# A change to a kernel

A Trainium2 kernel in raw Bass. Each change is traced through the code before it is run; then its result is given, and at the end why.

## The inputs

The reference program's inputs, by name, type and shape:

~~~text
x: float32 [100000, 64]
src: int32 [50000]
dst: int32 [50000]
edge_attr_16: float32 [50000, 16]
L0_gnn_W_l: float32 [64, 64]
L0_gnn_b_l: float32 [64]
L0_gnn_W_r: float32 [64, 64]
L0_gnn_b_r: float32 [64]
L0_gnn_W_e: float32 [16, 64]
L0_gnn_att: float32 [4, 16]
L0_gnn_bias: float32 [64]
L0_gnn_gamma: float32 [64]
L0_gnn_beta: float32 [64]
L1_gnn_W: float32 [64, 64]
L1_gnn_b: float32 [64]
~~~

## The kernel

This version passes the check below. Parts that the changes do not touch are left out, as marked.

~~~python
from contextlib import ExitStack
import concourse.bass as bass
from concourse import mybir
F32 = mybir.dt.float32
I32 = mybir.dt.int32
U32 = mybir.dt.uint32
ALU = mybir.AluOpType
ACT = mybir.ActivationFunctionType
AX_X = mybir.AxisListType.X
P = 128
N = 100000
E = 50000
D = 64
ED = 16
H = 4
C = D // H
TILES = 49
BLOCKS = -(-E // (P * TILES))
EP = BLOCKS * P * TILES
GROUP = 7
GROUPS = TILES // GROUP
ALLT = BLOCKS * TILES
CNT = D
DEN = D + 1
REC = D + 1 + H
ROW = D + 1
ROWS = 24
DVE_ROWS = 4
CHUNK = P * ROWS
CHUNKS = -(-N // CHUNK)
ZROWS = -(-N // (P * BLOCKS * GROUPS))
NT = P * ZROWS * BLOCKS * GROUPS
# ... lines 33 to 38 left out
def build(nc, x, src, dst, ea, W_l, b_l, W_r, b_r, W_e, att, bias, gamma, beta, W2, b2, agg, x1t, out):
    ctx = ExitStack()
    with ctx:
        def sb(name, shape, dt=F32):
            return ctx.enter_context(nc.sbuf_tensor(name, shape, dt))
        def psum(name, shape):
            return ctx.enter_context(nc.psum_tensor(name, shape, F32))
        def sem(name):
            return ctx.enter_context(nc.semaphore(name))
        waits_passed = sem("waits_passed")
        def wait_alone(eng, signal, count):
            eng.wait_ge(signal, count)
            eng.sem_inc(waits_passed, 1)
        rec_flat = sb("rec", [P, ALLT * REC])
        rec = rec_flat[:, :].rearrange("p (t c) -> p t c", c=REC)
        src_i = sb("src_i", [P, ALLT + TILES], I32)
        row_i = sb("row_i", [P, ALLT], I32)
# ... lines 56 to 58 left out
        pen = sb("pen", [P, 2, TILES])
        is_end = sb("is_end", [P, ALLT])
        dis_dst = sb("dis_dst", [P, ALLT])
        idx_stage = [sb(f"idx_stage{s}", [P, 2 * GROUP], I32) for s in range(GROUPS)]
        ident = sb("ident", [P, P])
        ones = sb("ones", [1, P])
        eps = sb("eps", [P, 1])
# ... lines 66 to 73 stand in the diff
        b2_b = sb("b2_b", [P, D])
        bn_b = sb("bn_b", [P, D])
        b_rows = sb("b_rows", [1, 512])
# ... lines 77 to 89 left out
        statd = sb("statd", [P, ROWS, 6])
        nw = [sb(f"nw{s}", [P, 8, ROWS]) for s in range(2)]
        work = sb("work", [P, 8 * ROWS * ROW + 3 * ROWS * D])
        def pieces(sizes, at=0):
# ... lines 94 to 99 left out
        xd, ad, od, hd, sT = dense[0:4], dense[4:6], dense[6:8], dense[8:10], dense[10]
        vecs, bn, bn_ab = (sT[0:1, a * D:b * D].rearrange("p (j c) -> p j c", c=D) for a, b in ((0, 3), (3, 11), (11, 13)))
# ... lines 102 to 106 left out
        block_in = work[0:1, 3 * ALLT:3 * ALLT + CHUNKS * BLOCKS].rearrange("p (m k) -> p m k", k=BLOCKS)
# ... lines 108 to 118 left out
        ps_t = psum("ps_t", [P, 1536])
        ps_z = psum("ps_z", [P, 1536])
        ps_e = psum("ps_e", [P, 512])
        ps_c = psum("ps_c", [P, 512])
        ps_o = [ps_t[0:1, 1024:1024 + D], ps_z[0:1, 1024:1024 + D]]
        def t3(ap, c):
            return ap.rearrange("p (t c) -> p t c", c=c)
        def rows_of(ap):
            return t3(ap, ROW)[:, :, 0:D]
        def over_c(ap, n):
            return ap.unsqueeze(len(ap.shape)).to_broadcast(list(ap.shape) + [n])
        def over_r(ap, n):
            return ap.unsqueeze(1).to_broadcast([ap.shape[0], n] + list(ap.shape[1:]))
# ... lines 132 to 135 left out
        chunks_known = sem("chunks_known")
        agg_zeroed = sem("agg_zeroed")
        with nc.Block() as block:
            @block.sync
            def _(sp):
                def per_edge(ap):
                    return ap.rearrange("(k p t) -> p k t", p=P, t=TILES)
                def tile3(t):
                    return t[:, 0:ALLT].rearrange("p (k t) -> p k t", t=TILES)
                sp.dma_start(tile3(dst_i), per_edge(dst[1:1 + EP])).then_inc(edges_in, 16)
                sp.dma_start(tile3(prev_i), per_edge(dst[0:EP])).then_inc(edges_in, 16)
# ... lines 147 to 153 stand in the diff
                act.wait_ge(cleared, 4)
                act.dma_start(w_h[0:D, 0:D], W_l).then_inc(weights_in, 16)
# ... lines 156 to 160 left out
                for j in range(GROUP):
                    act.dma_start(w_ea[k0:k0 + 1, j * 2 * D:j * 2 * D + D], b_l.unsqueeze(0)).then_inc(weights_in, 16)
                    act.dma_start(w_ea[k0:k0 + 1, j * 2 * D + D:(j + 1) * 2 * D], b_l.unsqueeze(0)).then_inc(weights_in, 16)
                    act.dma_start(w_ea[k0 + 1:k0 + 2, j * 2 * D + D:(j + 1) * 2 * D], b_r.unsqueeze(0)).then_inc(weights_in, 16)
                act.dma_start(w_2[0:D, 0:D], W2).then_inc(weights_in, 16)
                act.dma_start(w_2[D:2 * D, D:2 * D], W2).then_inc(weights_in, 16)
# ... lines 167 to 169 left out
            @block.gpsimd
            def _(pool):
                pool.memset(ident[:, :], 0.0).then_inc(ident_zero, 1)
# ... lines 173 to 182 stand in the diff
                dve.memset(zero, 0.0).then_inc(cleared, 1)
                dve.memset(w_h[:, :], 0.0).then_inc(cleared, 1)
                dve.memset(w_ea[:, :], 0.0).then_inc(cleared, 1)
                dve.memset(w_2[:, :], 0.0).then_inc(cleared, 1)
                dve.memset(ones[:, :], 1.0)
                dve.memset(eps[:, :], LN_EPS)
                dve.memset(stat_sum[:, :], 0.0)
                dve.memset(run_m[:, :], -BIG)
                dve.memset(run_v[:, :], 0.0)
                for s in range(2):
                    dve.memset(ea_in[s][:, GROUP * ED:GROUP * ED + 2], 1.0)
                dve.memset(src_i[:, ALLT:ALLT + TILES], 0)
                dve.memset(dstg_i[:, ALLT:ALLT + TILES], 0)
                dve.wait_ge(edges_in, 80)
# ... lines 197 to 204 stand in the diff
                dve.drain()
# ... lines 206 to 212 stand in the diff
            return k * (GROUPS - GROUPS // 2) + g // 2 if g % 2 == 0 else k * (GROUPS // 2) + g // 2
        def norm_sums(dve, st, out, n):
            half = D // 2
            dve.tensor_tensor(out[:, 0, 0:n], st[:, 0:n, 1], st[:, 0:n, 4], ALU.add)
            dve.tensor_tensor(out[:, 1, 0:n], st[:, 0:n, 1], st[:, 0:n, 4], ALU.subtract)
            dve.tensor_tensor(out[:, 6, 0:n], st[:, 0:n, 2], st[:, 0:n, 5], ALU.add)
            dve.drain()
            dve.tensor_tensor(out[:, 1, 0:n], out[:, 1, 0:n], out[:, 1, 0:n], ALU.mult)
            dve.drain()
            return dve.scalar_tensor_tensor(out=out[:, 2, 0:n], in0=out[:, 1, 0:n], scalar=half / 2.0,
                                            in1=out[:, 6, 0:n], op0=ALU.mult, op1=ALU.add)
# ... lines 224 to 250 left out
        sum_rows_t = sem("sum_rows_t")
        sum_run = sem("sum_run")
# ... lines 253 to 258 stand in the diff
                for g in range(1, GROUPS):
                    group(k, g)
                before(k, last)
                if not last:
                    group(k + 1, 0)
                finish_block(k)
            group(0, 0)
# ... lines 266 to 271 stand in the diff
                ea_r = ea.rearrange("(k p t) c -> k p (t c)", p=P, t=TILES)
                with sp.Fori(0, BLOCKS) as k:
                    for g in range(GROUPS):
                        s, use = g % 2, slot_use(k, g)
                        sp.wait_ge(ea_turned[s], use + 1)
                        sp.dma_start(ea_in[s][:, 0:GROUP * ED],
                                     ea_r[bass.ds(k, 1), :, g * GROUP * ED:(g + 1) * GROUP * ED]
# ... lines 279 to 285 stand in the diff
                    for g in range(GROUPS):
                        s = g
                        wait_alone(pool, idx_staged, k * GROUPS + (g + 1))
                        wait_alone(pool, xg_free[g], k + 1)
                        for t in range(GROUP):
                            for side in range(2):
                                a = (2 * t + side) * D
                                i = side * GROUP + t
                                pool.indirect_dma_start(
# ... lines 295 to 300 stand in the diff
                    s, n = g, k * GROUPS + (g + 1)
                    act.wait_ge(var_ready, n)
                    act.activation(small[g][:, 3, :], small[g][:, 2, :], ACT.Sqrt, bias=eps[:, :],
                                   scale=1.0 / D).then_inc(std_ready, 1)
                    act.wait_ge(scale_ready, n)
                    act.wait_ge(hT_psum, n)
                    for r in range(2 * GROUP):
                        last = act.activation(hn[:, r * D:(r + 1) * D], xg[s][:, r * D:(r + 1) * D], ACT.Relu,
                                              bias=small[g][:, 5, r:r + 1], scale=small[g][:, 4, r:r + 1])
                    last.then_inc(h_ready, 1)
# ... lines 311 to 318 left out
                def take_turned(k, g):
                    s, use, n = g % 2, slot_use(k, g), k * GROUPS + (g + 1)
                    act.wait_ge(ea_turned[s], use + 2)
                    act.activation(ea_t[:, :], ps_e[0:GROUP * ED + 2, 0:P], ACT.Copy).then_inc(ea_t_ready, 1)
                    act.wait_ge(hT_psum, n + 1)
                    act.activation(hT, ps_t[:, 0:GROUP * P], ACT.Copy).then_inc(hT_ready, 1)
# ... lines 325 to 327 left out
                        take_z(k, g - 1)
                    take_turned(k, g)
# ... lines 330 to 338 stand in the diff
                    pe.sem_inc(ea_turned[s], 1)
                pe.sem_inc(hT_psum, 1)
                pe.sem_inc(stats_psum, 1)
                def group(k, g):
                    s, use, n = g % 2, slot_use(k, g), k * GROUPS + (g + 1)
                    pe.wait_ge(ea_landed[s], (use + 1) * 16)
                    pe.transpose(ps_e[0:GROUP * ED + 2, 0:P], ea_in[s][:, :], ident[:, :]).then_inc(ea_turned[s], 1)
                    pe.wait_ge(h_ready, n)
                    for t in range(GROUP):
                        last = pe.transpose(ps_t[:, t * P:(t + 1) * P], hn[:, t * P:(t + 1) * P], ident[:, :])
                    last.then_inc(hT_psum, 1)
# ... lines 350 to 359 left out
                def finish_block(k):
                    wait_alone(pe, max_rows, k + 1)
                    for j in range(2):
                        last = pe.transpose(ps_c[0:H, j * P:(j + 1) * P], pm[:, j, :], ident[:, :])
# ... lines 364 to 367 left out
                    for j in range(2):
                        last = pe.transpose(ps_c[0:REC, j * P:(j + 1) * P], pk[:, j, :], ident[:, :])
                    last.then_inc(sum_rows_t, 1)
                    wait_alone(pe, sum_run, k + 1)
                    pe.transpose(ps_e[:, 0:REC], run_v[:, 0:P], ident[0:REC, 0:REC]).then_inc(sum_carry, 1)
                    pe.wait_ge(o_squared, k + 1)
                    for j in range(2):
                        for t in range(TILES):
                            rhs = rec[:, bass.ds(k * TILES + t, 1), 0:D].rearrange("p t c -> p (t c)") if j == 0 else \
                                wide[:, t * D:(t + 1) * D]
                            last = pe.matmul(ps_o[j], end_blk[:, t:t + 1], rhs,
# ... lines 379 to 384 stand in the diff
                    a = k * TILES + g * GROUP
                    dve.tensor_copy(idx_stage[g][:, 0:GROUP], src_i[:, bass.ds(a, GROUP)])
                    dve.tensor_copy(idx_stage[g][:, GROUP:2 * GROUP], dstg_i[:, bass.ds(a, GROUP)]).then_inc(idx_staged, 1)
                def layer_norm(k, g):
# ... lines 389 to 394 left out
                    norm_sums(dve, stats, small[g], 2 * GROUP).then_inc(var_ready, 1)
# ... lines 396 to 432 left out
                def finish_block(k):
# ... lines 434 to 478 left out
                    last = ffac[:, :, TILES - 1]
# ... lines 480 to 485 left out
                    scan_over_partitions(dve, row_v, run_v, REC, ALU.mult, ALU.add, ps_c).then_inc(sum_run, 1)
# ... lines 487 to 490 left out
                    dve.tensor_tensor(w4, over_c(ffac_t[:, :, :], C),
                                      over_r(carry[:, 0:D].rearrange("p (h c) -> p h c", h=H), TILES), ALU.mult)
                    dve.tensor_tensor(wide_d[:, :, :], ffac_t[:, :, :], over_r(carry[:, DEN:DEN + H], TILES), ALU.mult)
# ... lines 494 to 499 stand in the diff
                    dve.drain()
# ... lines 501 to 660 stand in the diff
                dve.tensor_tensor(sq_m, mean, mean, ALU.mult)
                dve.drain()
                dve.scalar_tensor_tensor(out=var, in0=stat_sum[:, D:2 * D], scalar=1.0 / N, in1=sq_m,
                                         op0=ALU.mult, op1=ALU.subtract).then_inc(bn_var, 1)
                dve.wait_ge(bn_std, 1)
                dve.wait_ge(vecs_in, 48)
# ... lines 667 to 673 left out
                dve.tensor_tensor(bn[:, 7, :], bn[:, 6, :], bn_ab[:, 0, :], ALU.mult)
                dve.drain()
                dve.tensor_tensor(bn_ab[:, 1, :], bn[:, 7, :], vecs[:, 2, :], ALU.add).then_inc(bn_row, 1)
# ... lines 677 to 696 stand in the diff
                    dve.drain()
                    dve.tensor_scalar(t.bitcast(I32), v.bitcast(I32), 1, None, ALU.arith_shift_right)
# ... lines 699 to 701 left out
                    for _ in range(3):
                        dve.scalar_tensor_tensor(out=t, in0=y, scalar=-0.5, in1=y, op0=ALU.mult, op1=ALU.mult)
                        dve.drain()
                        dve.tensor_tensor(t, t, v, ALU.mult)
                        dve.drain()
                        dve.scalar_tensor_tensor(out=y, in0=t, scalar=1.5, in1=y, op0=ALU.add, op1=ALU.mult)
# ... lines 708 to 718 stand in the diff
                    dve.drain().then_inc(q["sums_free"][s], 1)
                def add_x(chunk):
                    m, s, u, s4, _ = chunk
                    dve.wait_ge(x1_gelu, m + 1)
                    dve.tensor_tensor(rows_of(od[s]), t3(xd[s4][:, 0:ROWS * D], D), rows_of(od[s]), ALU.add)
                    dve.drain().then_inc(q["made"][s], 1)
                    dve.drain().then_inc(q["free"][s4], 1)
                def step(at):
                    if at(0):
                        sums(at(0))
                        scale_shift(at(0))
# ... lines 730 to 736 stand in the diff
                    dve.sem_inc(q["sums_free"][s], 1)
                over_chunks(dve, step)
        idx2_staged = sem("idx2_staged")
        gathered2 = [sem(f"gathered2_{s}") for s in range(GROUPS)]
        x1g_free = [sem(f"x1g_free{s}") for s in range(GROUPS)]
# ... lines 742 to 745 left out
        rows2 = sem("rows2")
# ... lines 747 to 753 stand in the diff
                    for g in range(GROUPS):
                        s = g
                        wait_alone(pool, idx2_staged, k * GROUPS + (g + 1))
                        wait_alone(pool, x1g_free[g], k + 1)
                        for t in range(GROUP):
                            pool.indirect_dma_start(
# ... lines 760 to 765 stand in the diff
                    for g in range(GROUPS):
                        s, n = g, k * GROUPS + (g + 1)
                        act.wait_ge(var2_ready, n)
                        act.activation(small[g][:, 3, 0:GROUP], small[g][:, 2, 0:GROUP], ACT.Sqrt, bias=eps[:, :],
                                       scale=1.0 / D).then_inc(std2_ready, 1)
                        wait_alone(act, scale2_ready, n)
                        for r in range(GROUP):
                            last = act.activation(rec[:, bass.ds(k * TILES + (g * GROUP + r), 1), 0:D]
                                                  .rearrange("p t c -> p (t c)"), xg[s][:, r * ROW:r * ROW + D], ACT.Relu,
# ... lines 775 to 780 stand in the diff
                    wait_alone(pe, rows2, k + 1)
                    for j in range(2):
                        last = pe.transpose(ps_c[0:D, j * P:(j + 1) * P], pk[:, j, 0:D], ident[:, :])
# ... lines 784 to 789 stand in the diff
                for g in range(GROUPS):
                    dve.sem_inc(x1g_free[g], 1)
                    dve.tensor_copy(idx_stage[g][:, 0:GROUP], src_i[:, g * GROUP:(g + 1) * GROUP]).then_inc(idx2_staged, 1)
                with dve.Fori(0, BLOCKS) as k:
                    blk = bass.ds(k * TILES, TILES)
                    for g in range(GROUPS):
# ... lines 796 to 804 left out
                        rstd, scale, shift = small[g][:, 6, 0:GROUP], small[g][:, 4, 0:GROUP], small[g][:, 5, 0:GROUP]
# ... lines 806 to 821 left out
                    scan_over_partitions(dve, row_v, run_v, D, ALU.mult, ALU.add, ps_c).then_inc(run2, 1)
# ... lines 823 to 825 left out
                    w3 = t3(wide, D)
                    dve.tensor_tensor(w3, over_c(first[:, blk], D), over_r(carry[:, 0:D], TILES), ALU.mult)
                    dve.drain()
# ... lines 829 to 896 stand in the diff
                    row_stats(dve, xd[s4], ROW, s).then_inc(out_var, 1)
                def scale_shift(chunk):
                    m, s, u, s4, u4 = chunk
                    dis, rstd, inv_deg = t3(xd[s4], ROW)[:, :, D], nw[s][:, 6, 0:ROWS], nw[s][:, 7, 0:ROWS]
                    scale, shift = nw[s][:, 4, 0:ROWS], nw[s][:, 5, 0:ROWS]
                    dve.tensor_tensor(inv_deg, dis, dis, ALU.mult)
                    dve.wait_ge(out_std, m + 1)
# ... lines 904 to 932 left out
                def step(at):
                    if at(0):
                        sums(at(0))
                        scale_shift(at(0))
                    if at(1):
                        add_sum(at(1))
                    if at(2):
                        finish(at(2))
                    if at(1):
                        add_bias(at(1))
                for s in range(4):
                    dve.sem_inc(f["free"][s], 1)
                for s in range(2):
                    dve.sem_inc(f["sums_free"][s], 1)
# ... lines 947 to 962 left out
    agg = nc.dram_tensor("agg", (NT, ROW), F32, kind="Internal").ap()
    x1t = nc.dram_tensor("x1t", (N, ROW), F32, kind="Internal").ap()
# ... lines 965 to 968 left out
~~~

## The check

Each version is built for the chip and then run in the instruction-level simulator with its race detector on. The run must end, and the outputs must be finite and agree with the reference within bounds. A version can fail by a data race, a semaphore race, a deadlock, NaN or inf, wrong values, a read of memory that it has not written, or a refusal by the build. The simulator fills memory that was never written with NaN and refuses most reads of bytes that still belong to an earlier tile. The race detector takes semaphore waits and drains, with what follows from them, as order. Queue order serves between TensorE's matmuls and transposes, except in the row-tile case below; on another engine it does not order a compute instruction's write after an earlier compute instruction's read, whatever the distance. It also counts as data races, when nothing orders them, two engines on one PSUM bank and 32-partition quadrant, reads included; two matmuls from different row tiles of one tiling mode into one bank and quadrant; and two Pool instructions in which different Q7 cores both read or both write the same 16 partitions, the cores being counted from each operand's start partition. A wait on an engine's compute instruction covers its earlier compute instructions. Most reads of SBUF or PSUM bytes last written under another tensor's name are refused, padding included.

## Change 1, to the kernel above

~~~diff
--- before.py
+++ after.py
@@ -66,8 +66,8 @@
         w_h = sb("w_h", [P, 2 * D])
         w_ea = sb("w_ea", [GROUP * ED + 2, GROUP * 2 * D])
         w_2 = sb("w_2", [P, 2 * D])
-        block_last = sb("block_last", [1, BLOCKS], I32)
-        chunk_first = sb("chunk_first", [1, CHUNKS], I32)
+        block_first = sb("block_first", [1, BLOCKS], I32)
+        chunk_last = sb("chunk_last", [1, CHUNKS], I32)
         blocks_f = sb("blocks_f", [1, CHUNKS])
         blocks_needed = sb("blocks_needed", [1, CHUNKS], I32)
         att_b = sb("att_b", [P, D])
@@ -147,7 +147,7 @@
                 sp.dma_start(tile3(next_i), per_edge(dst[2:2 + EP])).then_inc(edges_in, 16)
                 sp.dma_start(tile3(src_i), per_edge(src)).then_inc(edges_in, 16)
                 every = dst[1:1 + EP].rearrange("(k r) -> k r", r=P * TILES)
-                sp.dma_start(block_last[:, :], every[:, P * TILES - 1:P * TILES].rearrange("k o -> o k"),
+                sp.dma_start(block_first[:, :], every[:, 0:1].rearrange("k o -> o k"),
                              allow_slow_non_contiguous=True).then_inc(edges_in, 16)
             @block.scalar
             def _(act):
@@ -173,10 +173,10 @@
                 pool.wait_ge(ident_zero, 1)
                 pool.affine_select(out=ident[:, :], in_=ident[:, :], compare_op=ALU.not_equal, fill=1.0,
                                    base=0, pattern=[[-1, P]], channel_multiplier=1).then_inc(ident_zero, 1)
-                pool.iota(chunk_first[:, :], pattern=[[-CHUNK, CHUNKS]], base=(CHUNKS - 1) * CHUNK,
+                pool.iota(chunk_last[:, :], pattern=[[CHUNK, CHUNKS]], base=CHUNK - 1,
                           channel_multiplier=0).then_inc(chunks_known, 1)
                 pool.wait_ge(chunks_known, 1)
-                pool.memset(chunk_first[:, 0:1], N - CHUNK).then_inc(chunks_known, 1)
+                pool.memset(chunk_last[:, CHUNKS - 1:CHUNKS], N - 1).then_inc(chunks_known, 1)
                 pool.wait_ge(ident_zero, 2)
             @block.vector
             def _(dve):
@@ -197,8 +197,8 @@
                 dve.wait_ge(chunks_known, 2)
                 dve.tensor_tensor(same[:, :], dst_i[:, :], prev_i[:, :], ALU.is_equal)
                 dve.tensor_tensor(is_end[:, :], dst_i[:, :], next_i[:, :], ALU.not_equal)
-                dve.tensor_tensor(block_in, over_r(block_last[:, :], CHUNKS),
-                                  over_c(chunk_first[:, :], BLOCKS), ALU.is_ge)
+                dve.tensor_tensor(block_in, over_r(block_first[:, :], CHUNKS),
+                                  over_c(chunk_last[:, :], BLOCKS), ALU.is_le)
                 before = t3(prev_i[:, :], TILES)[:, :, 0]
                 dve.tensor_tensor(t3(first[:, :], TILES), t3(dst_i[:, :], TILES), over_c(before, TILES), ALU.is_equal)
                 dve.tensor_scalar(dstg_i[:, 0:ALLT], dst_i[:, :], float(N - 1), None, ALU.min)
@@ -206,7 +206,7 @@
                 dve.reduce_sum(blocks_f[:, :], block_in, AX_X)
                 dve.tensor_scalar(dis_dst[:, :], is_end[:, :], -SKIP, SKIP, ALU.mult, ALU.add)
                 dve.drain()
-                dve.tensor_copy(blocks_needed[:, :], blocks_f[:, :])
+                dve.tensor_scalar(blocks_needed[:, :], blocks_f[:, :], 1.0, None, ALU.max)
                 dve.tensor_tensor(row_i[:, :], dst_i[:, :], dis_dst[:, :], ALU.add)
                 dve.drain()
         def slot_use(k, g):
@@ -253,6 +253,10 @@
         sum_carry = sem("sum_carry")
         o_ready = sem("o_ready")
         o_squared = sem("o_squared")
+        degree_ready = sem("degree_ready")
+        degree_std = sem("degree_std")
+        o_blocks_made = sem("o_blocks_made")
+        edges_done = sem("edges_done")
         stats_psum = sem("stats_psum")
         def over_groups(eng, group, finish_block, before):
             def one_block(k, last):
@@ -266,6 +270,94 @@
             with eng.Fori(0, BLOCKS - 1) as k:
                 one_block(k, False)
             one_block(BLOCKS - 1, True)
+        def chunk_at(ap, w, m):
+            start = N - CHUNK if isinstance(m, int) and m == CHUNKS - 1 else m * CHUNK
+            return ap[bass.ds(start, CHUNK), :].rearrange("(p r) c -> p (r c)", p=P)
+        def over_chunks(eng, step):
+            peeled = 4
+            def fixed(m):
+                def at(lag):
+                    c = m - lag
+                    return (c, c % 2, c // 2, c % 4, c // 4) if 0 <= c < CHUNKS else None
+                return at
+            def looped(i, j):
+                def at(lag):
+                    c = j - lag
+                    return (i * 4 + c, c % 2, i * 2 + c // 2, c % 4, i + c // 4)
+                return at
+            for m in range(peeled):
+                step(fixed(m))
+            assert (CHUNKS - 1 - peeled) % 4 == 0
+            with eng.Fori(0, (CHUNKS - 1 - peeled) // 4) as i:
+                for j in range(peeled, peeled + 4):
+                    step(looped(i, j))
+            for m in range(CHUNKS - 1, CHUNKS + 2):
+                step(fixed(m))
+        def first_use(u):
+            return isinstance(u, int) and u == 0
+        def dense_sems(tag):
+            return {n: [sem(f"{tag}_{n}{s}") for s in range(slots)]
+                    for n, slots in (("landed", 4), ("free", 4), ("sums_landed", 2), ("sums_free", 2), ("made", 2), ("stored", 2))}
+        def dense_loads(sp, q, table, w, tiles, stored_blocks):
+            def load(at):
+                if at(0):
+                    m, s, u, s4, u4 = at(0)
+                    sp.wait_ge(q["free"][s4], u4 + 1)
+                    sp.dma_start(tiles[s4][:, 0:ROWS * w], chunk_at(table, w, m)).then_inc(q["landed"][s4], 16)
+                    sp.wait_ge(q["sums_free"][s], u + 1)
+                    sp.wait_ge(stored_blocks, sp.value_load(blocks_needed[0:1, bass.ds(m, 1)], min_val=1, max_val=BLOCKS))
+                    sp.dma_start(ad[s], chunk_at(agg, ROW, m)).then_inc(q["sums_landed"][s], 16)
+            over_chunks(sp, load)
+        def dense_store(eng, q, table, w, chunk):
+            m, s, u, _, _ = chunk
+            eng.wait_ge(q["made"][s], u + 1)
+            if isinstance(m, int) and m == CHUNKS - 1:
+                eng.wait_ge(q["stored"][(m - 1) % 2], 16 * ((m - 1) // 2 + 1))
+            eng.dma_start(chunk_at(table, w, m), od[s][:, 0:ROWS * w]).then_inc(q["stored"][s], 16)
+        def scatter_blocks(pool, stored, stored_blocks, block_ready):
+            def finished(j):
+                pool.wait_ge(stored[j % 2], 16 * TILES * (j // 2 + 1))
+                pool.sem_inc(stored_blocks, 1)
+            for j in range(BLOCKS):
+                pool.wait_ge(block_ready, j + 1)
+                for t in range(TILES):
+                    a = j * TILES + t
+                    pool.indirect_dma_start(
+                        agg, bass.IndirectOffsetOnAxis(ap=row_i[:, a:a + 1].bitcast(U32), axis=0),
+                        rec[:, a, 0:ROW], None, bounds_check=N - 1, oob_is_err=False).then_inc(stored[j % 2], 16)
+                    if j and t == 2:
+                        finished(j - 1)
+            finished(BLOCKS - 1)
+        def row_stats(dve, tile, w, s):
+            for r in range(ROWS):
+                dve.bn_stats(statd[:, r, :], tile[:, r * w:r * w + D])
+            dve.drain()
+            return norm_sums(dve, statd, nw[s], ROWS)
+        def normalize_rows(act, tile, w, s, rows):
+            for r in rows:
+                last = act.activation(hd[s][:, r * D:(r + 1) * D], tile[:, r * w:r * w + D], ACT.Relu,
+                                      bias=nw[s][:, 5, r:r + 1], scale=nw[s][:, 4, r:r + 1])
+            return last
+        def scale_rows(dve, tile, w, s):
+            for r in range(DVE_ROWS):
+                dve.tensor_scalar(hd[s][:, r * D:(r + 1) * D], tile[:, r * w:r * w + D],
+                                  nw[s][:, 4, r:r + 1], nw[s][:, 5, r:r + 1], ALU.mult, ALU.add)
+        bn_var = sem("bn_var")
+        bn_std = sem("bn_std")
+        bn_row = sem("bn_row")
+        bn_psum = sem("bn_psum")
+        o_stored = [sem(f"o_stored{j}") for j in range(2)]
+        o_blocks = sem("o_blocks")
+        x1_o = sem("x1_o")
+        vecs_in = sem("vecs_in")
+        vecs_copied = sem("vecs_copied")
+        x1_sum = sem("x1_sum")
+        x1_scale = sem("x1_scale")
+        x1_h = sem("x1_h")
+        x1_gelu = sem("x1_gelu")
+        q = dense_sems("x1")
+        z = [ps_t, ps_z]
+        oa = sT
         with nc.Block() as block:
             @block.sync
             def _(sp):
@@ -279,7 +371,10 @@
                                      .rearrange("k p c -> p (k c)")).then_inc(ea_landed[s], 16)
                         sp.dma_start(agg[bass.ds((k * GROUPS + g) * (P * ZROWS), P * ZROWS), :]
                                      .rearrange("(p r) c -> p (r c)", p=P), zero).then_inc(agg_zeroed, 16)
-                sp.wait_ge(agg_zeroed, 16 * BLOCKS * GROUPS)
+                for j, v in enumerate((bias, gamma, beta)):
+                    sp.dma_start(vecs[:, j, :], v.unsqueeze(0)).then_inc(vecs_in, 16)
+                sp.wait_ge(edges_done, 1)
+                dense_loads(sp, q, x, D, xd, o_blocks)
             @block.gpsimd
             def _(pool):
                 with pool.Fori(0, BLOCKS) as k:
@@ -295,6 +390,8 @@
                                     xg[s][:, a:a + D], None, x,
                                     bass.IndirectOffsetOnAxis(ap=idx_stage[s][:, i:i + 1].bitcast(U32), axis=0),
                                     bounds_check=N - 1, oob_is_err=False).then_inc(gathered[s], 16)
+                pool.wait_ge(agg_zeroed, 16 * BLOCKS * GROUPS)
+                scatter_blocks(pool, o_stored, o_blocks, o_blocks_made)
             @block.scalar
             def _(act):
                 def normalize(k, g):
@@ -330,9 +427,32 @@
                 def finish_block(k):
                     act.wait_ge(expo_in, k + 1)
                     act.activation(expo, expo, ACT.Exp).then_inc(expo_out, 1)
+                    act.wait_ge(degree_ready, k + 1)
+                    act.activation(pen[:, 0, :], pen[:, 1, :], ACT.Sqrt).then_inc(degree_std, 1)
                     wait_alone(act, o_ready, k + 1)
                     act.activation(t3(wide, D), rec[:, bass.ds(k * TILES, TILES), 0:D], ACT.Square).then_inc(o_squared, 1)
                 over_groups(act, group, finish_block, lambda k, last: take_z(k, GROUPS - 1))
+                act.wait_ge(bn_var, 1)
+                act.activation(bn[:, 4, :], bn[:, 1, :], ACT.Sqrt, bias=eps[0:1, :], scale=1.0).then_inc(bn_std, 1)
+                def step(at):
+                    if at(0):
+                        m, s, _, s4, _ = at(0)
+                        act.wait_ge(x1_scale, m + 1)
+                        normalize_rows(act, xd[s4], D, s, range(0, ROWS // 2))
+                    if at(1):
+                        m, s, u, _, _ = at(1)
+                        act.wait_ge(x1_sum, m + 1)
+                        if not first_use(u):
+                            act.wait_ge(q["stored"][s], u * 16)
+                        act.activation(rows_of(od[s]), t3(z[s][:, :], D), ACT.Gelu).then_inc(x1_gelu, 1)
+                    if at(0):
+                        m, s, _, s4, _ = at(0)
+                        normalize_rows(act, xd[s4], D, s, range(ROWS // 2, ROWS)).then_inc(x1_h, 1)
+                    if at(2):
+                        dense_store(act, q, x1t, ROW, at(2))
+                over_chunks(act, step)
+                for s in range(2):
+                    act.wait_ge(q["stored"][s], 16 * ((CHUNKS + 1 - s) // 2))
             @block.tensor
             def _(pe):
                 for s in range(2):
@@ -379,6 +499,27 @@
                                              start=(t == 0), stop=(t == TILES - 1))
                     last.then_inc(stats_psum, 1)
                 over_groups(pe, group, finish_block, lambda k, last: None)
+                pe.wait_ge(bn_row, 1)
+                pe.matmul(ps_c[:, 0:2 * D], ones[:, :], bn_ab[:, :, :].rearrange("p j c -> p (j c)"),
+                          start=True, stop=True).then_inc(bn_psum, 1)
+                pe.wait_ge(vecs_copied, 1)
+                def step(at):
+                    if at(0):
+                        m, s, u, _, _ = at(0)
+                        if not first_use(u):
+                            pe.wait_ge(x1_gelu, m - 1)
+                        for j in range(ROWS * D // 512):
+                            pe.matmul(z[s][:, j * 512:(j + 1) * 512], ones[:, :], b_rows[:, :], start=True, stop=False)
+                        pe.wait_ge(x1_o, m + 1)
+                        for j in range(ROWS * D // 512):
+                            pe.matmul(z[s][:, j * 512:(j + 1) * 512], ident[:, :], oa[:, j * 512:(j + 1) * 512],
+                                      start=False, stop=False)
+                        pe.wait_ge(x1_h, m + 1)
+                        for j in range(ROWS * D // 512):
+                            last = pe.matmul(z[s][:, j * 512:(j + 1) * 512], ident[:, :], hd[s][:, j * 512:(j + 1) * 512],
+                                             start=False, stop=True)
+                        last.then_inc(x1_sum, 1)
+                over_chunks(pe, step)
             @block.vector
             def _(dve):
                 def stage_indices(k, g):
@@ -494,6 +635,7 @@
                     dve.scalar_tensor_tensor(out=rec[:, blk, CNT], in0=first[:, blk], scalar=carry[:, CNT:CNT + 1],
                                              in1=rec[:, blk, CNT], op0=ALU.mult, op1=ALU.add)
                     dve.drain()
+                    dve.tensor_scalar(pen[:, 1, :], rec[:, blk, CNT], 1.0, None, ALU.add).then_inc(degree_ready, 1)
                     dve.tensor_tensor(rec[:, blk, 0:D], rec[:, blk, 0:D], t3(wide, D), ALU.add)
                     dve.scalar_tensor_tensor(out=wide_d[:, :, :], in0=wide_d[:, :, :], scalar=1e-16,
                                              in1=rec[:, blk, DEN:DEN + H], op0=ALU.add, op1=ALU.add)
@@ -501,160 +643,18 @@
                     dve.reciprocal(wide_d[:, :, :], wide_d[:, :, :])
                     dve.drain()
                     dve.tensor_tensor(heads, heads, over_c(wide_d[:, :, :], C), ALU.mult).then_inc(o_ready, 1)
+                    dve.wait_ge(degree_std, k + 1)
+                    dve.reciprocal(dis_dst[:, blk], pen[:, 0, :])
+                    dve.drain()
+                    dve.tensor_scalar(rec[:, blk, CNT], dis_dst[:, blk], -1.0, None, ALU.add)
+                    dve.drain().then_inc(o_blocks_made, 1)
                 for j in range(2):
                     dve.memset(ps_o[j], 0.0)
                 dve.drain()
                 layer_norm(0, 0)
                 over_groups(dve, group, finish_block, before_next)
                 add_stats(BLOCKS)
-                dve.drain()
-        def chunk_at(ap, w, m):
-            start = N - CHUNK if isinstance(m, int) and m == 0 else (CHUNKS - 1 - m) * CHUNK if isinstance(m, int) \
-                else (CHUNKS - 1) * CHUNK - m * CHUNK
-            return ap[bass.ds(start, CHUNK), :].rearrange("(p r) c -> p (r c)", p=P)
-        def over_chunks(eng, step):
-            peeled = 5
-            def fixed(m):
-                def at(lag):
-                    c = m - lag
-                    return (c, c % 2, c // 2, c % 4, c // 4) if 0 <= c < CHUNKS else None
-                return at
-            def looped(i, j):
-                def at(lag):
-                    c = j - lag
-                    return (i * 4 + c, c % 2, i * 2 + c // 2, c % 4, i + c // 4)
-                return at
-            for m in range(peeled):
-                step(fixed(m))
-            assert (CHUNKS - peeled) % 4 == 0
-            with eng.Fori(0, (CHUNKS - peeled) // 4) as i:
-                for j in range(peeled, peeled + 4):
-                    step(looped(i, j))
-            for m in range(CHUNKS, CHUNKS + 2):
-                step(fixed(m))
-        def first_use(u):
-            return isinstance(u, int) and u == 0
-        def dense_sems(tag):
-            return {n: [sem(f"{tag}_{n}{s}") for s in range(slots)]
-                    for n, slots in (("landed", 4), ("free", 4), ("sums_landed", 2), ("sums_free", 2), ("made", 2), ("stored", 2))}
-        def dense_loads(sp, q, table, w, tiles, stored_blocks):
-            def load(at):
-                if at(0):
-                    m, s, u, s4, u4 = at(0)
-                    sp.wait_ge(q["free"][s4], u4 + 1)
-                    sp.dma_start(tiles[s4][:, 0:ROWS * w], chunk_at(table, w, m)).then_inc(q["landed"][s4], 16)
-                    sp.wait_ge(q["sums_free"][s], u + 1)
-                    sp.wait_ge(stored_blocks, sp.value_load(blocks_needed[0:1, bass.ds(m, 1)], min_val=1, max_val=BLOCKS))
-                    sp.dma_start(ad[s], chunk_at(agg, ROW, m)).then_inc(q["sums_landed"][s], 16)
-            over_chunks(sp, load)
-        def dense_store(eng, q, table, w, chunk):
-            m, s, u, _, _ = chunk
-            eng.wait_ge(q["made"][s], u + 1)
-            eng.dma_start(chunk_at(table, w, m), od[s][:, 0:ROWS * w]).then_inc(q["stored"][s], 16)
-            if first_use(u) and s == 0:
-                eng.wait_ge(q["stored"][0], 16)
-        def scatter_blocks(pool, stored, stored_blocks, block_ready=None):
-            def finished(j):
-                pool.wait_ge(stored[j % 2], 16 * TILES * (j // 2 + 1))
-                pool.sem_inc(stored_blocks, 1)
-            for j, k in enumerate(range(BLOCKS - 1, -1, -1)):
-                if block_ready is not None:
-                    pool.wait_ge(block_ready, j + 1)
-                for t in range(TILES):
-                    a = k * TILES + t
-                    pool.indirect_dma_start(
-                        agg, bass.IndirectOffsetOnAxis(ap=row_i[:, a:a + 1].bitcast(U32), axis=0),
-                        rec[:, a, 0:ROW], None, bounds_check=N - 1, oob_is_err=False).then_inc(stored[j % 2], 16)
-                    if j and t == 2:
-                        finished(j - 1)
-            finished(BLOCKS - 1)
-        def row_stats(dve, tile, w, s):
-            for r in range(ROWS):
-                dve.bn_stats(statd[:, r, :], tile[:, r * w:r * w + D])
-            dve.drain()
-            return norm_sums(dve, statd, nw[s], ROWS)
-        def normalize_rows(act, tile, w, s, rows):
-            for r in rows:
-                last = act.activation(hd[s][:, r * D:(r + 1) * D], tile[:, r * w:r * w + D], ACT.Relu,
-                                      bias=nw[s][:, 5, r:r + 1], scale=nw[s][:, 4, r:r + 1])
-            return last
-        def scale_rows(dve, tile, w, s):
-            for r in range(DVE_ROWS):
-                dve.tensor_scalar(hd[s][:, r * D:(r + 1) * D], tile[:, r * w:r * w + D],
-                                  nw[s][:, 4, r:r + 1], nw[s][:, 5, r:r + 1], ALU.mult, ALU.add)
-        cnt_std = sem("cnt_std")
-        bn_var = sem("bn_var")
-        bn_std = sem("bn_std")
-        bn_row = sem("bn_row")
-        bn_psum = sem("bn_psum")
-        o_stored = [sem(f"o_stored{j}") for j in range(2)]
-        o_blocks = sem("o_blocks")
-        o_scaled = sem("o_scaled")
-        vecs_in = sem("vecs_in")
-        vecs_copied = sem("vecs_copied")
-        x1_sum = sem("x1_sum")
-        x1_scale = sem("x1_scale")
-        x1_h = sem("x1_h")
-        x1_z = sem("x1_z")
-        x1_gelu = sem("x1_gelu")
-        q = dense_sems("x1")
-        z = [ps_t, ps_z]
-        with nc.Block() as block:
-            @block.gpsimd
-            def _(pool):
-                scatter_blocks(pool, o_stored, o_blocks, o_scaled)
-            @block.sync
-            def _(sp):
-                for j, v in enumerate((bias, gamma, beta)):
-                    sp.dma_start(vecs[:, j, :], v.unsqueeze(0)).then_inc(vecs_in, 16)
-                dense_loads(sp, q, x, D, xd, o_blocks)
-            @block.tensor
-            def _(pe):
-                pe.wait_ge(bn_row, 1)
-                pe.matmul(ps_c[:, 0:2 * D], ones[:, :], bn_ab[:, :, :].rearrange("p j c -> p (j c)"),
-                          start=True, stop=True).then_inc(bn_psum, 1)
-                pe.wait_ge(vecs_copied, 1)
-                def step(at):
-                    if at(0):
-                        m, s, u, _, _ = at(0)
-                        if not first_use(u):
-                            pe.wait_ge(x1_gelu, m - 1)
-                        for j in range(ROWS * D // 512):
-                            pe.matmul(z[s][:, j * 512:(j + 1) * 512], ones[:, :], b_rows[:, :], start=True, stop=False)
-                        pe.wait_ge(x1_z, m + 1)
-                        for j in range(ROWS * D // 512):
-                            last = pe.matmul(z[s][:, j * 512:(j + 1) * 512], ident[:, :], hd[s][:, j * 512:(j + 1) * 512],
-                                             start=False, stop=True)
-                        last.then_inc(x1_sum, 1)
-                over_chunks(pe, step)
-            @block.scalar
-            def _(act):
-                act.wait_ge(bn_var, 1)
-                act.activation(bn[:, 4, :], bn[:, 1, :], ACT.Sqrt, bias=eps[0:1, :], scale=1.0).then_inc(bn_std, 1)
-                act.activation(dis_dst[:, :], rec[:, :, CNT], ACT.Copy, bias=1.0, scale=1.0)
-                act.drain()
-                act.activation(dis_dst[:, :], dis_dst[:, :], ACT.Sqrt).then_inc(cnt_std, 1)
-                def step(at):
-                    if at(0):
-                        m, s, _, s4, _ = at(0)
-                        act.wait_ge(x1_scale, m + 1)
-                        normalize_rows(act, xd[s4], D, s, range(0, ROWS // 2))
-                    if at(1):
-                        m, s, u, _, _ = at(1)
-                        act.wait_ge(x1_sum, m + 1)
-                        if not first_use(u):
-                            act.wait_ge(q["stored"][s], u * 16)
-                        act.activation(rows_of(od[s]), t3(z[s][:, :], D), ACT.Gelu).then_inc(x1_gelu, 1)
-                    if at(0):
-                        m, s, _, s4, _ = at(0)
-                        normalize_rows(act, xd[s4], D, s, range(ROWS // 2, ROWS)).then_inc(x1_h, 1)
-                    if at(2):
-                        dense_store(act, q, x1t, ROW, at(2))
-                over_chunks(act, step)
-                for s in range(2):
-                    act.wait_ge(q["stored"][s], 16 * ((CHUNKS + 1 - s) // 2))
-            @block.vector
-            def _(dve):
+                dve.drain().then_inc(edges_done, 1)
                 mean, var, sq_m, rstd = (bn[:, j, :] for j in range(4))
                 dve.tensor_scalar(mean, stat_sum[:, 0:D], 1.0 / N, None, ALU.mult)
                 dve.drain()
@@ -677,20 +677,15 @@
                 dve.wait_ge(bn_psum, 1)
                 dve.tensor_copy(bn_b[:, :], ps_c[:, 0:D])
                 dve.tensor_copy(t3(b_rows[:, :], D), over_r(bn_ab[:, 1, :], 512 // D))
-                dve.wait_ge(cnt_std, 1)
-                dve.reciprocal(dis_dst[:, :], dis_dst[:, :])
                 dve.drain().then_inc(vecs_copied, 1)
-                dve.tensor_scalar(rec[:, :, CNT], dis_dst[:, :], -1.0, None, ALU.add)
-                for j in range(BLOCKS - 1, -1, -1):
-                    part = rec[:, j * TILES:(j + 1) * TILES, 0:D]
-                    dve.tensor_tensor(part, part, over_r(bn_b[:, :], TILES), ALU.mult).then_inc(o_scaled, 1)
-                dve.drain()
                 def sums(chunk):
                     m, s, _, s4, u4 = chunk
                     dve.wait_ge(q["landed"][s4], (u4 + 1) * 16)
                     row_stats(dve, xd[s4], D, s)
                 def scale_shift(chunk):
-                    m, s, _, s4, u4 = chunk
+                    m, s, u, s4, u4 = chunk
+                    if not first_use(u):
+                        dve.wait_ge(x1_h, m - 1)
                     v, y, t = nw[s][:, 3, :], nw[s][:, 4, :], nw[s][:, 6, :]
                     dve.drain()
                     dve.tensor_scalar(v, nw[s][:, 2, :], 1.0 / D, LN_EPS, ALU.mult, ALU.add)
@@ -708,11 +703,12 @@
                         dve.drain()
                     dve.scalar_tensor_tensor(out=nw[s][:, 5, :], in0=nw[s][:, 0, :], scalar=-0.5,
                                              in1=y, op0=ALU.mult, op1=ALU.mult).then_inc(x1_scale, 1)
-                def add_h(chunk):
-                    m, s, u, s4, _ = chunk
+                def scale_o(chunk):
+                    m, s, u, _, _ = chunk
                     dve.wait_ge(q["sums_landed"][s], (u + 1) * 16)
-                    dve.wait_ge(x1_h, m + 1)
-                    dve.tensor_tensor(t3(hd[s], D), t3(hd[s], D), rows_of(ad[s]), ALU.add).then_inc(x1_z, 1)
+                    if not (isinstance(m, int) and m == 0):
+                        dve.wait_ge(x1_sum, m)
+                    dve.tensor_tensor(t3(oa, D), rows_of(ad[s]), over_r(bn_b[:, :], ROWS), ALU.mult).then_inc(x1_o, 1)
                     if not first_use(u):
                         dve.wait_ge(q["stored"][s], u * 16)
                     dve.tensor_scalar(t3(od[s], ROW)[:, :, D], t3(ad[s], ROW)[:, :, CNT], 1.0, None, ALU.add)
@@ -730,7 +726,7 @@
                     if at(2):
                         add_x(at(2))
                     if at(1):
-                        add_h(at(1))
+                        scale_o(at(1))
                 for s in range(4):
                     dve.sem_inc(q["free"][s], 1)
                 for s in range(2):
@@ -747,7 +743,24 @@
         rows2_t = sem("rows2_t")
         run2 = sem("run2")
         carry2 = sem("carry2")
+        m_stored = [sem(f"m_stored{j}") for j in range(2)]
+        m_blocks = sem("m_blocks")
+        m_blocks_made = sem("m_blocks_made")
+        out_var = sem("out_var")
+        out_std = sem("out_std")
+        out_scale = sem("out_scale")
+        out_h = sem("out_h")
+        out_s = sem("out_s")
+        s_psum = sem("s_psum")
+        sT_ready = sem("sT_ready")
+        y_psum = sem("y_psum")
+        y_taken = sem("y_taken")
+        f = dense_sems("out")
         with nc.Block() as block:
+            @block.sync
+            def _(sp):
+                sp.wait_ge(m_blocks_made, BLOCKS)
+                dense_loads(sp, f, x1t, ROW, xd, m_blocks)
             @block.gpsimd
             def _(pool):
                 with pool.Fori(0, BLOCKS) as k:
@@ -760,6 +773,7 @@
                                 xg[s][:, t * ROW:(t + 1) * ROW], None, x1t,
                                 bass.IndirectOffsetOnAxis(ap=idx_stage[s][:, t:t + 1].bitcast(U32), axis=0),
                                 bounds_check=N - 1, oob_is_err=False).then_inc(gathered2[s], 16)
+                scatter_blocks(pool, m_stored, m_blocks, m_blocks_made)
             @block.scalar
             def _(act):
                 with act.Fori(0, BLOCKS) as k:
@@ -775,6 +789,28 @@
                                                   bias=small[g][:, 5, r:r + 1], scale=small[g][:, 4, r:r + 1])
                         last.then_inc(h2_ready, 1)
                         act.drain().then_inc(x1g_free[s], 1)
+                def step(at):
+                    if at(0):
+                        m, s, u, s4, _ = at(0)
+                        act.wait_ge(out_var, m + 1)
+                        act.activation(nw[s][:, 3, 0:ROWS], nw[s][:, 2, 0:ROWS], ACT.Sqrt, bias=eps[:, :],
+                                       scale=1.0 / D).then_inc(out_std, 1)
+                        act.wait_ge(out_scale, m + 1)
+                        if not first_use(u):
+                            act.wait_ge(s_psum, m - 1)
+                        normalize_rows(act, xd[s4], ROW, s, range(DVE_ROWS, ROWS // 2))
+                    if at(1):
+                        m = at(1)[0]
+                        act.wait_ge(s_psum, m + 1)
+                        act.activation(sT, ps_t[:, :], ACT.Copy).then_inc(sT_ready, 1)
+                    if at(0):
+                        m, s, u, s4, _ = at(0)
+                        normalize_rows(act, xd[s4], ROW, s, range(ROWS // 2, ROWS)).then_inc(out_h, 1)
+                    if at(2):
+                        dense_store(act, f, out, D, at(2))
+                over_chunks(act, step)
+                for s in range(2):
+                    act.wait_ge(f["stored"][s], 16 * ((CHUNKS + 1 - s) // 2))
             @block.tensor
             def _(pe):
                 with pe.Fori(0, BLOCKS) as k:
@@ -784,6 +820,20 @@
                     last.then_inc(rows2_t, 1)
                     wait_alone(pe, run2, k + 1)
                     pe.transpose(ps_e[:, 0:D], run_v[0:D, 0:P], ident[0:D, 0:D]).then_inc(carry2, 1)
+                def step(at):
+                    if at(0):
+                        m, s, _, _, _ = at(0)
+                        wait_alone(pe, out_s, m + 1)
+                        for j in range(ROWS // 2):
+                            last = pe.transpose(ps_t[:, j * P:(j + 1) * P], hd[s][:, j * P:(j + 1) * P], ident[:, :])
+                        last.then_inc(s_psum, 1)
+                        pe.wait_ge(y_taken, m + 1)
+                        pe.wait_ge(sT_ready, m + 1)
+                        for j in range(ROWS // 2):
+                            last = pe.matmul(ps_z[:, j * P:(j + 1) * P], sT[:, j * P:(j + 1) * P], w_2[:, :],
+                                             start=True, stop=True)
+                        last.then_inc(y_psum, 1)
+                over_chunks(pe, step)
             @block.vector
             def _(dve):
                 dve.memset(run_v[:, :], 0.0)
@@ -829,68 +879,7 @@
                     dve.tensor_tensor(w3, w3, rec[:, blk, 0:D], ALU.add)
                     dve.drain()
                     dve.tensor_tensor(rec[:, blk, 0:D], w3, over_c(dis_dst[:, blk], D), ALU.mult)
-                    dve.drain()
-        m_stored = [sem(f"m_stored{j}") for j in range(2)]
-        m_blocks = sem("m_blocks")
-        out_var = sem("out_var")
-        out_std = sem("out_std")
-        out_scale = sem("out_scale")
-        out_h = sem("out_h")
-        out_s = sem("out_s")
-        s_psum = sem("s_psum")
-        sT_ready = sem("sT_ready")
-        y_psum = sem("y_psum")
-        y_taken = sem("y_taken")
-        f = dense_sems("out")
-        with nc.Block() as block:
-            @block.gpsimd
-            def _(pool):
-                scatter_blocks(pool, m_stored, m_blocks)
-            @block.sync
-            def _(sp):
-                dense_loads(sp, f, x1t, ROW, xd, m_blocks)
-            @block.scalar
-            def _(act):
-                def step(at):
-                    if at(0):
-                        m, s, u, s4, _ = at(0)
-                        act.wait_ge(out_var, m + 1)
-                        act.activation(nw[s][:, 3, 0:ROWS], nw[s][:, 2, 0:ROWS], ACT.Sqrt, bias=eps[:, :],
-                                       scale=1.0 / D).then_inc(out_std, 1)
-                        act.wait_ge(out_scale, m + 1)
-                        if not first_use(u):
-                            act.wait_ge(s_psum, m - 1)
-                        normalize_rows(act, xd[s4], ROW, s, range(DVE_ROWS, ROWS // 2))
-                    if at(1):
-                        m = at(1)[0]
-                        act.wait_ge(s_psum, m + 1)
-                        act.activation(sT, ps_t[:, :], ACT.Copy).then_inc(sT_ready, 1)
-                    if at(0):
-                        m, s, u, s4, _ = at(0)
-                        normalize_rows(act, xd[s4], ROW, s, range(ROWS // 2, ROWS)).then_inc(out_h, 1)
-                    if at(2):
-                        dense_store(act, f, out, D, at(2))
-                over_chunks(act, step)
-                for s in range(2):
-                    act.wait_ge(f["stored"][s], 16 * ((CHUNKS + 1 - s) // 2))
-            @block.tensor
-            def _(pe):
-                def step(at):
-                    if at(0):
-                        m, s, _, _, _ = at(0)
-                        wait_alone(pe, out_s, m + 1)
-                        for j in range(ROWS // 2):
-                            last = pe.transpose(ps_t[:, j * P:(j + 1) * P], hd[s][:, j * P:(j + 1) * P], ident[:, :])
-                        last.then_inc(s_psum, 1)
-                        pe.wait_ge(y_taken, m + 1)
-                        pe.wait_ge(sT_ready, m + 1)
-                        for j in range(ROWS // 2):
-                            last = pe.matmul(ps_z[:, j * P:(j + 1) * P], sT[:, j * P:(j + 1) * P], w_2[:, :],
-                                             start=True, stop=True)
-                        last.then_inc(y_psum, 1)
-                over_chunks(pe, step)
-            @block.vector
-            def _(dve):
+                    dve.drain().then_inc(m_blocks_made, 1)
                 def sums(chunk):
                     m, s, _, s4, u4 = chunk
                     dve.wait_ge(f["landed"][s4], (u4 + 1) * 16)
~~~

### Trace

1. The diff in order.
- `block_last`/`chunk_first` become `block_first`/`chunk_last`; the DMA, iota, memset and compare follow.
- `blocks_needed` is now `max(blocks_f, 1)`.
- New semaphores: `degree_ready`, `degree_std`, `o_blocks_made`, `edges_done`, `x1_o`, `m_blocks_made`.
- The helpers move up; chunks and blocks run upward, `peeled` is 4, and the last chunk is the short one.
- The x1 block joins the edge block and the out block joins the second edge block.
- SP's wait on `agg_zeroed` moves to Pool; `vecs` loads come before `edges_done`.
- Degree factors are made per block through `pen`; `bn_b` scaling moves from `rec` to `oa = sT`, which PE adds.

2. Chunk coverage. BLOCKS = 8, CHUNKS = 33, CHUNK = 3072. Fixed steps are 0 to 3, the loop runs (33-1-4)/4 = 7 trips over m = 4..31, then 32, 33 and 34 are fixed. Chunk 31 covers rows 95232..98303 and chunk 32 starts at 96928. In loop trip 0, j = 4, lag 2 gives c = 2, slot 0, use 1, so the slot numbers agree.

3. Do the overlapping stores of chunks 31 and 32 race? Before store 32, ACT waits `q["stored"][1]` at 16*(31//2+1) = 256. Slot 1 holds odd chunks, the sixteenth being 31, so 256 needs all of them. The same line serves `out`. The first-store wait is no longer needed, since chunk 0 now overlaps nothing.

4. Block counting. `block_first <= chunk_last` counts blocks whose first destination is not past the chunk. The scatter goes 0..7, so with edges sorted by destination the counted ones are a prefix. Chunk 0 has last row 3071 and chunk 32 has N-1. Values stay under 2^24, so fp32 comparison is exact. The maximum with 1 matches `min_val=1` and makes every agg read wait for at least one increment of `o_blocks`.

5. Does an agg load precede the zeroing? Pool now has `pool.wait_ge(agg_zeroed, 16 * BLOCKS * GROUPS)` before scattering, and `o_blocks` rises only afterwards. The agg load waits for that, so both zero-then-scatter and zero-then-read are ordered. Scatter parity: block j increments `stored[j%2]`; block j-2 of that parity was already waited for during j-1, so the counts do not mix.

6. Per-block degree. DVE writes `pen[:, 1, :]` after a drain and signals `degree_ready`. ACT, after Exp, waits for it and writes `pen[:, 0, :]`, then waits `o_ready`. DVE raises `o_ready` before waiting for `degree_std`, so there is no cycle. Then come reciprocal, drain, `rec[..., CNT]` write, drain with `o_blocks_made`. PE and ACT read only columns 0:D of `rec`, so the CNT write does not meet them. The earlier CNT read is before `degree_std`, whose chain covers it. `dis_dst` block k is filled before the second edge phase. The value is still 1/sqrt(count+1) - 1.

7. x1 schedule. At DVE step c the order is sums(c), scale_shift(c), add_x(c-2), scale_o(c-1). Does scale_shift(c) stall ACT? It waits `x1_h` >= c-1, chunks up to c-2, which ACT ends in step c-2. ACT there needs `x1_sum` for c-3, given by scale_o(c-3) at DVE step c-2. At c = 2, `x1_h` >= 1 is chunk 0, done in ACT step 0. scale_o(c-1) waits `stored` for chunk c-3, issued in ACT step c-1, whose needs are x1_scale(c-1), x1_sum(c-2) and made(c-3), all fed by earlier DVE work, and `stored` for chunk c-4, issued in ACT step c-2. The tail 33, 34 drains likewise. No cycle appears.

8. Buffer reuse there. `oa` is single: scale_o(m) waits `x1_sum` >= m, so PE has finished reading chunk m-1. `nw[s]` rows 4 and 5, which ACT reads, are rewritten only after the `x1_h` wait; the earlier sums writes rows 0, 1, 2 and 6. `hd[s]` for chunk m is written after ACT waited `x1_sum` m-1 in step m-1, covering chunk m-2. `z[s]` is rewritten after `x1_gelu` >= m-1. `od[s]` writers each wait `stored`. `xd` is released after `x1_gelu`, which follows `x1_sum` and `x1_h`.

9. `oa` covers `vecs`, `bn` and `bn_ab` on partition 0. Does scale_o(0) overwrite a live row? DVE passed `vecs_in` 48, `bn_std` and `bn_psum`, then copied `bn_ab` to `b_rows` and drained into `vecs_copied`. All readers are closed. The sum is unchanged: bias row, plus agg times `bn_b`, plus normalised x. The PE group starts with `start=True` per 512 columns, one bank each, and the last matmul ends it.

10. Early writes into `work`. `xd` loads wait `edges_done`, raised after DVE's drain following `add_stats(BLOCKS)`, when PE and ACT work has been consumed. Two things are not under it: the `vecs` DMAs into `sT` (from word 8*1560 + 2*1536 = 15552), and the zero-source DMAs, whose completion SP no longer awaits. Chunk 0's xd load may run before `agg_zeroed` is met; the next xd load follows `o_blocks`. DVE's `bn` writes are also not ordered after `agg_zeroed`. Whether `zero` or an edge buffer lies in `xd[0]` or the head of `sT` depends on the layout lines, which are left out. `block_in` at 3*ALLT suggests that index arrays fill the front of `work` in the first block, making a zero source inside `xd[0]` less likely. The printed lines show no overlap.

11. Second merge. SP waits `m_blocks_made` 8 before loading xd; each increment is a DVE drain after that block's last write, so ACT, PE and gathers have been consumed. Pool scatters block j after j+1, while ACT writes other blocks of `rec`. PE's loop uses `ps_c` and `ps_e`, the dense part `ps_t` and `ps_z`. `agg` reads of x1 end before this block.

12. Forecast. Waits and counts close everywhere printed. The riskiest access is the early write into `work` at `vecs` and `xd[0]`; the latter is guarded by `sp.wait_ge(edges_done, 1)`, while the former rests on an unseen layout. A pass is expected, with a data race there as the alternative.

Verdict before the run: it passes the check (chance of passing: 66 in 100).

### Result

The version passed the check.

## Why change 1 passed

A near version failed with a data race:

~~~text
RaceCondition: Single-core race (core 0)
WRITE(nw0) without proper synchronization with prior op READ(nw0) which is Activation instruction #1125, but this WRITE is only synchronized with Activation instructions through #1124.
Prior Instruction I-2565 : ACT Activation wait:S[x1_scale]>=1 out=[dt.float32@work_set+12480:[[17088, 128], [1, 64]]] in=[dt.float32@work_set:[[17088, 128], [1, 64]], dt.float32@nw0_set+120:[[192, 128], [1, 1]], dt.float32@nw0_set+96:[[192, 128], [1, 1]], 0] func=ActivationFunctionType.Relu 
[cut]
~~~

From that version to this one:

~~~diff
--- before.py
+++ after.py
@@ -684,5 +684,7 @@
                     row_stats(dve, xd[s4], D, s)
                 def scale_shift(chunk):
-                    m, s, _, s4, u4 = chunk
+                    m, s, u, s4, u4 = chunk
+                    if not first_use(u):
+                        dve.wait_ge(x1_h, m - 1)
                     v, y, t = nw[s][:, 3, :], nw[s][:, 4, :], nw[s][:, 6, :]
                     dve.drain()
~~~

The easiest place to break is the reuse of `nw[s]`, two slots for the chunks of the first dense pass. ACT reads rows 4 and 5 as scale and bias in `normalize_rows`; `scale_shift` on VectorE rewrites both.

The old `add_h` ran `dve.wait_ge(x1_h, m + 1)`, so before `scale_shift(c)` VectorE already knew that chunk c-2 was normalised. The change removes `add_h`. `scale_o(c-2)`, which precedes `scale_shift(c)`, waits for `x1_sum` >= c-2, that is chunks up to c-3, and not for it at all when its chunk is 0; its other waits, `sums_landed` and `stored`, are on DMAs. The `x1_gelu` wait in `add_x(c-2)` comes after `scale_shift(c)`.

The new `dve.wait_ge(x1_h, m - 1)` closes this: for m = 2 it asks for 1, chunk 0 whole. `sums` writes `nw` before that wait, but only rows 0, 1, 2 and 6.

The near version lacks just that wait. Its message names a write of `nw0` against ACT #1125, which waits `x1_scale` >= 1 and reads `nw0` at +120 and +96: rows 5 and 4 of 24 words, column 0, chunk 0's first row. The writing instruction is not named; it is likely `scale_shift` of chunk 2. The rule, from the check and the message, is that a write needs a wait covering an earlier read on another engine; the writer's own drains, as in `scale_shift`, do not cover it.

On a chip. No chip run of this version is shown, and a pass in the simulator leaves that open.

The trace in hindsight. The forecast was right. Step 8 decided it with "`nw[s]` rows 4 and 5, which ACT reads, are rewritten only after the `x1_h` wait", though it did not say that the removed `add_h` used to give this order.

One clause there is false: "`od[s]` writers each wait `stored`". `add_x` also writes `od[s]` and waits `x1_gelu`; the order comes through the Gelu activation and `scale_o`, which do wait `stored`. Step 1's "the last chunk is the short one" is also inexact: `chunk_at` takes `CHUNK` rows there too, starting at `N - CHUNK`, so that chunk overlaps the one before it.

Step 10 rested on left-out lines and guessed that a zero source inside `xd[0]` was less likely. The message puts the first chunk's input, `xd[0]`, at `work` +0; where `zero` lies stays unprinted. The simulator found no race at the `vecs` loads or the first `xd` load, which settles those doubts for this check.

To carry over. When a change deletes a step on one engine, list the waits deleted with it and, for each two-slot buffer, check that some remaining wait before the rewrite covers the other engine's read from two chunks back, not three.
